# A change to a kernel

A Trainium2 kernel in raw Bass. Each change is traced through the code before it is run; then its result is given, and at the end why.

## The inputs

From the reference program:

~~~python
kernel_name = 'mk_conv_preact_d2_conv_nhwc768_r4_5d087d'
~~~

The reference program's inputs, by name, type and shape:

~~~text
x: float32 [16, 32, 32, 192]
L0_conv_w_qkv: float32 [576, 192]
L0_conv_b_qkv: float32 [576]
L0_conv_w_proj: float32 [192, 192]
L0_conv_b_proj: float32 [192]
L0_conv_rel_pos_h: float32 [63, 16]
L0_conv_rel_pos_w: float32 [63, 16]
L1_conv_registers: float32 [16, 192]
L1_conv_qkv_w: float32 [576, 192]
L1_conv_qkv_b: float32 [576]
L1_conv_out_w: float32 [192, 192]
L1_conv_out_b: float32 [192]
~~~

## The kernel

This version passes the check below. Parts that the changes do not touch are left out, as marked.

~~~python
import concourse.bass as bass
from concourse import mybir
from contextlib import ExitStack
B, H, W, C = 16, 32, 32, 192
S = H * W
NH, D = 12, 16
G, GH = 3, 4
TT = S // 128
CH = C // 2
REG = 16
KW = S + 32
WIN = 7
EPS = 1e-5
BIG = 60000.0
ROWS_MAX = (96, 112)
ROWS_LO = 96
GC = GH * D
RELS = H // 4
UNITS = (16, 9)
STEPS = (64, 34)
ITEMS = (GH * TT * 2, GH * TT)
HALF_UNITS = ((8, 16), (6, 9))
SKIP = (6, 12)
SCORES, JOBS = 3, 3
TAIL = 2
RING = 2
def is_image(image, n):
    return isinstance(image, int) and image == n
def start_row(q):
    return min(max(q - WIN // 2, 0), H - WIN)
def key_rows(qt):
    return start_row(4 * qt), start_row(4 * qt + 3) + WIN
def query_rows(kt):
    seen = [q for q in range(H) if start_row(q) <= 4 * kt + 3 and start_row(q) + WIN > 4 * kt]
    return seen[0], seen[-1] + 1
def max_jobs(layer, image, g):
    return [("max", layer, image, g, n) for n in range(ITEMS[layer] + 1)]
def rel_jobs(image, g):
    return [("rel", 0, image, g, n) for n in range(RELS)]
def stat_jobs(layer, image):
    return [("stat", layer, image, 0, n) for n in range(2)]
def among(jobs, few, at, step):
    out, before = [], 0
    for n, job in enumerate(few):
        here = int(len(jobs) * (at + n * step))
        out += jobs[before:here] + [job]
        before = here
    return out + jobs[before:]
def work(jobs):
    return sum({"rel": 12, "stat": 1, "max": (6, 4)[j[1]]}[j[0]] for j in jobs)
def spread(jobs, steps, first):
    after, at = [[] for _ in range(steps)], 0
    for k, job in enumerate(jobs):
        after[first + at * (steps - TAIL - first) // work(jobs)].append(k)
        at += work([job])
    return after
def mains(layer, image, *parts):
    steps, full = STEPS[layer], sum(parts, [])
    if len(parts) == 1:
        after = spread(full, G * steps, SKIP[layer])
    else:
        after, at = [], 0
        for g, part in enumerate(parts):
            after += [[at + k for k in ks] for ks in spread(part, steps, 0 if g else SKIP[layer])]
            at += len(part)
    for g in range(G):
        yield "main", layer, image, g, (full, after[steps * g:steps * (g + 1)])
def block_stages(i0, i1, n0):
    none = ([], [])
    coming = rel_jobs(n0, 0) + among(max_jobs(0, n0, 0), rel_jobs(n0, 1), 0.0, 1 / RELS) if n0 is not None else []
    if i0 is not None:
        coming = among(coming, stat_jobs(1, i0), 0.6, 0.1)
    first = sum((max_jobs(1, i1, g) for g in range(G)), []) if i1 is not None else []
    if i1 is not None:
        yield "prep", 1, i1, None, none
    if i0 is not None:
        last = first
        if n0 is not None:
            yield "stats", 0, n0, None, none
            last = among(first, stat_jobs(0, n0), 0.4, 0.1)
        yield from mains(0, i0, among(max_jobs(0, i0, 1), rel_jobs(i0, 2), 0.0, 1 / RELS), max_jobs(0, i0, 2), last)
        yield "out", 0, i0, None, none
    else:
        yield "jobs", 1, i1, None, (first, [list(range(len(first)))])
    if n0 is not None:
        yield "prep", 0, n0, None, none
    if i0 is not None:
        yield "stats", 1, i0, None, none
    if i1 is not None:
        yield from mains(1, i1, coming)
        yield "out", 1, i1, None, none
    else:
        yield "jobs", 0, n0, None, (coming, [list(range(len(coming)))])
def before_loop():
    coming = rel_jobs(0, 0) + max_jobs(0, 0, 0) + rel_jobs(0, 1)
    yield "stats", 0, 0, None, ([], [])
    yield "jobs", 0, 0, None, (stat_jobs(0, 0), [[0, 1]])
    yield "prep", 0, 0, None, ([], [])
    yield "jobs", 0, 0, None, (coming, [list(range(len(coming)))])
    yield from block_stages(0, None, 1)
def after_loop():
    yield from block_stages(B - 1, B - 2, None)
    yield from block_stages(None, B - 1, None)
def attention_kernel(nc, x, wqkv0, bqkv0, wo0, bo0, relh, relw, regs, wqkv1, bqkv1, wo1, bo1, out):
    F32, F16 = mybir.dt.float32, mybir.dt.float16
    ALU, ACT, AX = mybir.AluOpType, mybir.ActivationFunctionType, mybir.AxisListType
    WQKV, BQKV, WO, BO = (wqkv0, wqkv1), (bqkv0, bqkv1), (wo0, wo1), (bo0, bo1)
# ... lines 108 to 110 left out
    with ctx:
        def sb(name, shape, dt=F32):
            return ctx.enter_context(nc.sbuf_tensor(name, shape, dt))
        def sem(name):
            return ctx.enter_context(nc.semaphore(name))
        def sems(name):
            return [sem(f"{name}_l0"), sem(f"{name}_l1")]
        A0, B0, K0 = (sb(n, [128, NH, S], F16) for n in ("A0", "B0", "K0"))
        A1, K1 = sb("A1", [128, NH, S], F16), sb("K1", [128, NH, KW], F16)
        A, K = (A0, A1), (K0, K1)
        V = [sb(f"V{n}", [128, TT, NH, D + 1]) for n in range(2)]
# ... lines 122 to 130 left out
        HI = flat[:, 0:G * S // 2].bitcast(F16).rearrange("p (g n) -> p g n", g=G)
        LO = flat[:, G * S // 2:G * S].bitcast(F16).rearrange("p (g n) -> p g n", g=G)
        WT = [sb(f"WT{n}", [CH + 1, 2, 3 * C]) for n in range(2)]
        WOT = [sb(f"WOT{n}", [CH + 1, 2, C]) for n in range(2)]
        ident = sb("ident", [128, 128])
        gmat = sb("gmat", [CH, CH])
        RT = sb("RT", [32, 2, 64], F16)
        xsum = sb("xsum", [128, 2, C])
        xsq = sb("xsq", [128, C])
        onecol = sb("onecol", [128, 1])
        st = sb("st", [CH, 2, 2])
        gs = sb("gs", [CH, 2, 2])
        nrm = sb("nrm", [CH, 4, 2])
        epsc = sb("epsc", [CH, 2])
        negh = sb("negh", [CH, 2])
        scratch = sb("scratch", [CH, 3])
        negone = sb("negone", [CH, 2])
        mx = sb("mx", [128, GH * TT, 2])
        mxc = sb("mxc", [128, GH * TT])
        mrow = [sb(f"mrow{n}", [GH * TT, G, 128], F16) for n in range(2)]
        rcp = sb("rcp", [128, 2, 4, NH])
        notlo = sb("notlo", [32, 1])
        wnat = flat[0:GC, 0:9 * C].rearrange("p (m c) -> p m c", m=9)
        wonat = flat[0:GC, 9 * C:12 * C].rearrange("p (m c) -> p m c", m=3)
        rtab = flat[0:63, 12 * C:12 * C + 64].rearrange("p (k c) -> p k c", k=2)
# ... lines 156 to 158 left out
        oneh = probs[0:32, 0, :, :].bitcast(F16).rearrange("p m n -> p (m n)").rearrange("p (m n) -> p m n", m=4)
        mask = probs[0:32, 1, :, :].bitcast(F16).rearrange("p m n -> p (m n)").rearrange("p (m n) -> p m n", m=4)
        ones = x1[0:1, :, :].bitcast(F16).rearrange("p t c -> p (t c)")[:, 0:KW]
        rhi = x1[0:GC, 4, 0:48].bitcast(F16).rearrange("p (g n) -> p g n", g=G)
        regT = x1[0:CH + 1, 6:8, 0:128]
        rlo = x1[0:GC, 5, 0:48].bitcast(F16).rearrange("p (g n) -> p g n", g=G)
        P = ctx.enter_context(nc.psum_tensor("P", [128, 8, 512], F32))
        def banks(a, n, rows=128):
            return P[0:rows, a:a + n, :].rearrange("p b n -> p (b n)")
        xin_in, xres_in = sem("xin_in"), sem("xres_in")
# ... lines 169 to 171 left out
        nb_done = sems("nb_done")
        xT_done = sems("xT_done")
        xn_act, xn_dve = sems("xn_act"), sems("xn_dve")
        qk_done = sems("qk_done")
        hi_done, lo_done = sems("hi_done"), sems("lo_done")
        v_done = sems("v_done")
        vc_done = sems("vc_done")
        q_in, k_in = sems("q_in"), sems("k_in")
        rel_done, relhi_done, rello_done = sem("rel_done"), sem("relhi_done"), sem("rello_done")
        smax_done = sems("smax_done")
        smax_used = sems("smax_used")
        comb_done = sem("comb_done")
        mrow_in = [[sem(f"mrow_in{g}_l{n}") for g in range(G)] for n in range(2)]
        st_done = sems("st_done")
        p_done = sems("p_done")
        pv_done = sems("pv_done")
# ... lines 188 to 196 left out
        out_in = sem("out_in")
        PER_ITEMS = [G * (n + 1) for n in ITEMS]
        PER_STEPS = [G * n for n in STEPS]
        PER_UNITS = [G * n for n in UNITS]
        PER_Q, PER_K = (16 * 16, 12 * 16), (8 * 16, 12 * 16)
        SUM_STEPS, POOL_STEPS = 3 * TT - 2, 3 * TT - 2 + 5
        ROWS_IN = (6 + NH - 1 + 12) * 16
# ... lines 204 to 206 left out
        consts_done = sem("consts_done")
        rows_done = sem("rows_done")
        rows_in = sem("rows_in")
# ... lines 210 to 217 left out
        regkv_done = sem("regkv_done")
        dve_set = sem("dve_set")
        pool_chain = sem("pool_chain")
        block = ctx.enter_context(nc.Block())
        SETUP_LOADS = 2 * (6 + 1 + 2 + 1)
        def qk_cols(t, k):
            return t[:, 0:2 * C].rearrange("p (g k c) -> p g k c", g=G, k=2)[:, :, k, :]
        def run_stages(eng, stage):
            for s in before_loop():
                stage(*s)
            with eng.Fori(1, B - 1) as i:
                for s in block_stages(i, i - 1, i + 1):
                    stage(*s)
            for s in after_loop():
                stage(*s)
        def consumed(job):
            kind, layer, image, group, n = job
            if kind == "rel":
                return rello_done, (image * G + group) * RELS + n + 1
            if kind == "stat":
                return stat_used[layer], image * 2 + n + 1
            return smax_used[layer], image * PER_ITEMS[layer] + group * (ITEMS[layer] + 1) + n + 1
        def job_bank(at):
            return SCORES + at % JOBS
        def rel_views(at, g, n, *operands):
            heads = slice(GH * g, GH * g + GH)
            rows, cols = (P[r:r + 32, job_bank(at), :].rearrange("p (a h q) -> p a h q", a=4, h=GH) for r in (32, 64))
            yield (rows.rearrange("p a h q -> p h a q"),
                   *(t[32:64, heads, 128 * n:128 * n + 128].rearrange("p h (a q) -> p h a q", a=4) for t in operands))
            yield (cols.rearrange("p a h q -> p h q a"),
                   *(t[64:96, heads, 0:S].rearrange("p h (q w) -> p h q w", w=W)[:, :, :, 4 * n:4 * n + 4]
                     for t in operands))
        def rows_to_operands(queue, L, im, part, copies, done, take_wait=None):
            def wait(ready):
                queue.wait_ge(ready[L], im * G + G)
                if take_wait:
                    take_wait((hi_done, lo_done).index(ready))
            wait(hi_done)
            for n, (dst, r, src) in enumerate(copies):
                if src is LO and copies[n - 1][2] is HI:
                    wait(lo_done)
                for j in range(GH):
                    row = part * GC + D * j
                    queue.dma_start(dst[r:r + D, j:NH:GH, 0:S], src[row:row + D, :, :]).then_inc(done, 16)
        @block.sync
        def _(sp):
            sp.dma_start(xin[:], x_t[0]).then_inc(xin_in, 16)
            for n in range(2):
                if n:
                    sp.wait_ge(tr_done, 24)
                sp.dma_start(wnat, WQKV[n].rearrange("(m p) c -> p m c", p=GC)).then_inc(w_in[n], 16)
                sp.dma_start(wonat, WO[n].rearrange("(m p) c -> p m c", p=GC)).then_inc(w_in[n], 16)
                bias = BQKV[n].rearrange("(a n) -> a n", a=1)
                for k in range(2):
                    sp.dma_start(qk_cols(WT[n][CH:CH + 1, 1, :], k),
                                 bias[:, k * C:(k + 1) * C].rearrange("a (g c) -> a g c", g=G)).then_inc(w_in[n], 16)
                sp.dma_start(WT[n][CH:CH + 1, 1, 2 * C:3 * C], bias[:, 2 * C:3 * C]).then_inc(w_in[n], 16)
                sp.dma_start(WOT[n][CH:CH + 1, 1, :], BO[n].rearrange("(a n) -> a n", a=1)).then_inc(w_in[n], 16)
                if n == 0:
                    for k, t in enumerate((relh, relw)):
                        for half in range(2):
                            sp.dma_start(rtab[:, k, half * D:(half + 1) * D], t).then_inc(tab_in, 16)
                    sp.wait_ge(scratch_zero, 1)
                    for j in range(GH):
                        sp.dma_start(rnat[32 * j:32 * j + REG, :], regs).then_inc(tab_in, 16)
            sp.wait_ge(rows_done, 1)
            for r, n in ((32, 0), (64, 1)):
                sp.dma_start(K0[r:r + 32, :, :],
                             oneh[:, n:n + 1, :].broadcast_to((32, NH, S))).then_inc(rows_in, 16)
            for r, n in ((48, 0), (80, 1)):
                sp.dma_start(K1[r:r + 32, :, 0:S],
                             oneh[:, 2 + n:3 + n, :].broadcast_to((32, NH, S))).then_inc(rows_in, 16)
                sp.dma_start(A1[r:r + 32, :, :],
                             mask[:, n:n + 1, :].broadcast_to((32, NH, S))).then_inc(rows_in, 16)
            for h in range(NH):
                sp.dma_start(K1[112:113, h, :], ones).then_inc(rows_in if h < NH - 1 else out_in, 16)
            sp.wait_ge(regkv_done, 1)
            for r, src in ((0, rhi), (16, rlo), (32, rhi)):
                for j in range(GH):
                    sp.dma_start(K1[r:r + D, j:NH:GH, S:KW], src[D * j:D * j + D, :, :]).then_inc(rows_in, 16)
            def stage(kind, L, im, g, jobs):
                if kind == "prep":
                    rows_to_operands(sp, L, im, 0, (((A0, 0, HI), (A0, 16, HI), (B0, 0, LO), (B0, 16, LO)),
                                                    ((A1, 0, HI), (A1, 16, HI), (A1, 32, LO)))[L], q_in[L])
                for at in sum(jobs[1], []):
                    job = jobs[0][at]
                    what, layer, image, group, n = job
                    if what == "max" and n == ITEMS[layer]:
                        sp.wait_ge(*consumed(job))
                        r = ROWS_MAX[layer]
                        sp.dma_start(A[layer][r:r + 1, GH * group:GH * group + GH, :],
                                     mrow[layer][:, group, :]).then_inc(mrow_in[layer][group], 16)
                if kind == "main" and L == 0 and g == 0 and not is_image(im, B - 1):
                    sp.wait_ge(xT_done[0], im * 4 + 4)
                    sp.dma_start(xin[:], x_t[im + 1]).then_inc(xin_in, 16)
                if kind == "main" and L == 0 and g == 1:
                    if not is_image(im, 0):
                        sp.wait_ge(xT_done[1], im * 4)
                        sp.wait_ge(x1_copied, im)
                    sp.dma_start(xres[:], x_t[im]).then_inc(xres_in, 16)
                if kind == "out" and L == 1:
                    sp.wait_ge(res_done[1], im * 4 + 4)
                    sp.dma_start(out_t[im], x1[:]).then_inc(out_in, 16)
            run_stages(sp, stage)
            sp.wait_ge(out_in, 16 * B + 16)
        @block.gpsimd
        def _(pool):
            step = [0]
            def chained(ins):
                step[0] += 1
                ins.then_inc(pool_chain, 1)
                pool.wait_ge(pool_chain, step[0])
            nc.gpsimd.memset(rnat, 0.0).then_inc(scratch_zero, 1)
            nc.gpsimd.memset(negh[:], -0.5)
            nc.gpsimd.memset(epsc[:], EPS)
# ... lines 333 to 344 left out
            nc.gpsimd.memset(onecol[:], 1.0)
            nc.gpsimd.memset(negone[:], -1.0)
            chained(nc.gpsimd.memset(notlo[:], -1.0))
            chained(nc.gpsimd.memset(notlo[0:D, :], 0.0))
            chained(nc.gpsimd.memset(regT[CH:CH + 1, :, :], 0.0))
            nc.gpsimd.memset(regT[CH:CH + 1, 1, :].rearrange("p (j r) -> p j r", j=GH)[:, :, 0:REG],
                             1.0).then_inc(consts_done, 1)
            for n, v in ((0, 1.0), (1, 1.0), (2, BIG), (3, BIG)):
                chained(nc.gpsimd.memset(oneh[:, n, :], v))
                o = oneh[:, n, :].rearrange("p (a b) -> p a b", b=W)
                pat = [[-1, H], [0, W]] if n % 2 == 0 else [[0, H], [-1, W]]
                chained(nc.gpsimd.affine_select(out=o, in_=o, compare_op=ALU.is_equal, fill=0.0, base=0,
                                                pattern=pat, channel_multiplier=1))
            R = WIN // 2
            for n in range(2):
                chained(nc.gpsimd.memset(mask[:, n, :], 0.0))
                m = mask[:, n, :].rearrange("p (a b) -> p a b", b=W)
                def select(lo, hi, base, step_q, cm):
                    sub = m[:, lo:hi, :] if n == 0 else m[:, :, lo:hi]
                    pat = [[step_q, hi - lo], [0, W]] if n == 0 else [[0, H], [step_q, hi - lo]]
                    chained(nc.gpsimd.affine_select(out=sub, in_=sub, compare_op=ALU.is_ge, fill=-BIG,
                                                    base=base, pattern=pat, channel_multiplier=cm))
                select(0, R + 1, WIN - 1, 0, -1)
                select(H - R - 1, H, WIN - H, 0, 1)
                select(R + 1, H - R - 1, R - (R + 1), -1, 1)
                select(R + 1, H - R - 1, R + (R + 1), 1, -1)
            nc.gpsimd.memset(ones, 1.0).then_inc(rows_done, 1)
            def take_wait(n=2):
                nc.gpsimd.tensor_tensor(scratch[:, n:n + 1], negone[:, 0:1], negone[:, 1:2], ALU.mult)
            def statistics(L, im):
                tt, step = nc.gpsimd.tensor_tensor, [0]
                def counted(ins):
                    step[0] += 1
                    ins.then_inc(pool_steps[L], 1)
                def wait_steps():
                    pool.wait_ge(pool_steps[L], im * POOL_STEPS + step[0])
                if L == 0:
                    pool.wait_ge(xin_in, im * 16 + 16)
                else:
                    pool.wait_ge(res_done[0], im * 4 + 4)
                src = xres if L else xin
                counted(tt(xsum[:, 0, :], src[:, 0, :], src[:, 1, :], ALU.add))
                counted(tt(xsum[:, 1, :], src[:, 0, :], src[:, 0, :], ALU.mult))
                for t in range(1, TT):
                    if t > 1:
                        wait_steps()
                        counted(tt(xsum[:, 0, :], xsum[:, 0, :], src[:, t, :], ALU.add))
                    counted(tt(xsq[:], src[:, t, :], src[:, t, :], ALU.mult))
                    wait_steps()
                    counted(tt(xsum[:, 1, :], xsum[:, 1, :], xsq[:], ALU.add))
                assert step[0] == SUM_STEPS
                pool.wait_ge(stat_used[L], im * 2 + 2)
                counted(tt(nrm[:, 0, :], gs[:, :, 0], gs[:, :, 0], ALU.mult))
                wait_steps()
                counted(tt(nrm[:, 1, :], gs[:, :, 1], nrm[:, 0, :], ALU.subtract))
                wait_steps()
                counted(tt(nrm[:, 1, :], nrm[:, 1, :], epsc[:], ALU.add))
                wait_steps()
                counted(tt(nrm[:, 2, :], nrm[:, 1, :], negh[:], ALU.pow))
                wait_steps()
                counted(tt(nrm[:, 3, :], gs[:, :, 0], nrm[:, 2, :], ALU.mult))
                wait_steps()
                tt(nrm[:, 3, :], nrm[:, 3, :], negone[:], ALU.mult).then_inc(nb_done[L], 1)
                assert step[0] == POOL_STEPS
            def stage(kind, L, im, g, jobs):
                if kind == "stats":
                    statistics(L, im)
                if kind == "prep":
                    rows_to_operands(pool, L, im, 1, (((K0, 0, HI), (K0, 16, LO)),
                                                      ((K1, 0, HI), (K1, 32, HI), (K1, 16, LO)))[L], k_in[L],
                                     take_wait)
                if kind == "prep" and L == 1:
                    pool.wait_ge(res_done[0], im * 4 + 4)
                    pool.wait_ge(out_in, im * 16 + 16)
                    take_wait()
                    nc.gpsimd.tensor_copy(x1[:], xres[:]).then_inc(x1_copied, 1)
            run_stages(pool, stage)
        @block.scalar
        def _(act):
            def copy(out_, in_, scale=1.0):
                return nc.scalar.activation(out_, in_, ACT.Copy, scale=scale)
            for n in range(2):
                act.wait_ge(w_in[n], 16 * 6)
                kb = qk_cols(WT[n][CH:CH + 1, 1, :], 1)
                copy(kb, kb, D ** -0.5).then_inc(kb_done, 1)
                for t in range(24):
                    m, c = t // 2, t % 2
                    act.wait_ge(tr_done, 24 * n + t + 1)
                    if m < 6:
                        dst = qk_cols(WT[n][0:CH, c, :], m // G)[:, m % G, :]
                    elif m < 9:
                        dst = WT[n][0:CH, c, m * GC:(m + 1) * GC]
                    else:
                        dst = WOT[n][0:CH, c, (m - 9) * GC:(m - 8) * GC]
                    copy(dst, P[0:CH, t % 4, 0:GC], D ** -0.5 if m // G == 1 else 1.0).then_inc(wt_done, 1)
            prepared = []
            def stage(kind, L, im, g, jobs):
                if kind == "prep":
                    act.wait_ge(nb_done[L], im + 1)
                    for half in range(2):
                        act.wait_ge(xT_done[L], im * 4 + 2 * half + 1)
                        nc.scalar.activation(xn[0:CH, 0, 512 * half:512 * half + 512], P[0:CH, half, :], ACT.Identity,
                                             bias=nrm[:, 3, 0:1], scale=nrm[:, 2, 0:1]).then_inc(xn_act[L], 1)
                    for m, b in enumerate((6, 4, 0)):
                        act.wait_ge(qk_done[L], im * G + m + 1)
                        copy(HI[:, m, :], banks(b, 2)).then_inc(hi_done[L], 1)
                    for n, b in enumerate((2, 3, 6, 7)):
                        act.wait_ge(v_done[L], im * 4 + n + 1)
                        copy(V[L][:, 2 * n:2 * n + 2, :, 0:D],
                             P[:, b, 0:2 * C].rearrange("p (t h d) -> p t h d", t=2, h=NH)).then_inc(vc_done[L], 1)
                    prepared.append((L, im))
                if kind == "jobs":
                    for at in sum(jobs[1], []):
                        high_part(jobs[0][at], at)
                if kind == "main":
                    base, ubase = im * PER_STEPS[L] + g * STEPS[L], im * PER_UNITS[L] + g * UNITS[L]
                    step = 0
                    after = jobs[1]
                    for u in range(UNITS[L]):
                        if u >= RING or g:
                            act.wait_ge(pv_done[L], ubase + u - RING + 1)
                        for j in range(2 if L and u == 0 else GH):
                            act.wait_ge(st_done[L], base + step + 1)
                            n = 512 if L == 0 or u == 0 else W * (query_rows(u - 1)[1] - query_rows(u - 1)[0])
                            nc.scalar.activation(probs[:, (g * UNITS[L] + u) % RING, j, 0:n],
                                                 P[:, (g * STEPS[L] + step) % SCORES, 0:n],
                                                 ACT.Exp).then_inc(p_done[L], 1)
                            for at in after[step]:
                                high_part(jobs[0][at], at)
                            step += 1
                        if u == HALF_UNITS[L][0] + 1:
                            copy_out(L, im, g, ubase, 0)
                    copy_out(L, im, g, ubase, 1)
                if kind == "out":
                    for half in range(2):
                        act.wait_ge(ob_done[L], im * 2 + half + 1)
                        copy(xn[0:CH, :, half * 512:(half + 1) * 512],
                             P[0:CH, 2 * half:2 * half + 2, :]).then_inc(obc_done[L], 1)
            def high_part(job, at):
                if job[0] == "rel":
                    act.wait_ge(rel_done, consumed(job)[1])
                    for src, dst in rel_views(at, job[3], job[4], A0):
                        last = copy(dst, src)
                    last.then_inc(relhi_done, 1)
            def copy_out(L, im, g, ubase, half):
                while prepared:
                    pl, pi = prepared.pop()
                    act.wait_ge(q_in[pl], (pi + 1) * PER_Q[pl])
                    act.wait_ge(k_in[pl], (pi + 1) * PER_K[pl])
                act.wait_ge(pv_done[L], ubase + HALF_UNITS[L][half])
                copy(oraw[:, g, half * 512:(half + 1) * 512], P[:, 6 + half, :]).then_inc(o_done[L], 1)
            run_stages(act, stage)
        @block.vector
        def _(dve):
            V_ = nc.vector
# ... lines 500 to 518 left out
            dve.wait_ge(reg_done, 1)
            V_.tensor_copy(rhi, P[0:GC, 0:G, 0:32]).then_inc(reghi_done, 1)
            dve.wait_ge(reghi_done, 1)
            V_.tensor_tensor(rlo, P[0:GC, 0:G, 0:32], rhi, ALU.subtract)
            for j in range(GH):
                r = slice(32 * j, 32 * j + 32)
                last = V_.tensor_copy(vreg[r, :, 32 * j:32 * j + D],
                                      P[r, 3, 0:C].rearrange("p (g c) -> p g c", g=G)[:, :, D * j:D * j + D])
            last.then_inc(regkv_done, 1)
            def stage(kind, L, im, g, jobs):
                if kind == "prep":
                    dve.wait_ge(nb_done[L], im + 1)
                    for half in range(2):
                        dve.wait_ge(xT_done[L], im * 4 + 2 * half + 2)
                        V_.tensor_scalar(xn[0:CH, 1, 512 * half:512 * half + 512], P[0:CH, 2 + half, :],
                                         nrm[:, 2, 1:2], nrm[:, 3, 1:2], ALU.mult, ALU.add).then_inc(xn_dve[L], 1)
                    for m, b in enumerate((6, 4, 0)):
                        dve.wait_ge(hi_done[L], im * G + m + 1)
                        V_.tensor_tensor(LO[:, m, :], banks(b, 2), HI[:, m, :],
                                         ALU.subtract).then_inc(lo_done[L], 1)
                for at in sum(jobs[1], []):
                    job = jobs[0][at]
                    what, layer, image, group, n = job
                    used, value = consumed(job)
                    if what == "rel":
                        dve.wait_ge(relhi_done, value)
                        for src, low, high in rel_views(at, group, n, B0, A0):
                            last = V_.tensor_tensor(low, src, high, ALU.subtract)
                        last.then_inc(used, 1)
                        continue
                    if what == "stat":
                        dve.wait_ge(stat_done[layer], value)
                        V_.tensor_copy((st, gs)[n][:].rearrange("p a b -> p (a b)"),
                                       P[0:CH, job_bank(at), 0:4]).then_inc(used, 1)
                        continue
                    dve.wait_ge(smax_done[layer], value)
                    bank = P[:, job_bank(at), :]
                    if n == ITEMS[layer]:
                        V_.tensor_scalar(mrow[layer][:, group, :], bank[0:GH * TT, 0:128], -1.0, None,
                                         ALU.mult).then_inc(used, 1)
                    elif layer == 0:
                        V_.reduce_max(mx[:, n // 2, n % 2:n % 2 + 1], bank, AX.X).then_inc(used, 1)
                        if n == ITEMS[0] - 1:
                            dve.wait_ge(used, value)
                            V_.tensor_reduce(mxc[:], mx[:], AX.X, ALU.max).then_inc(comb_done, 1)
                    else:
                        lo, hi = key_rows(n % TT)
                        V_.reduce_max(mxc[:, n:n + 1], bank[:, 0:W * (hi - lo) + REG], AX.X).then_inc(used, 1)
                if kind == "out":
                    dve.wait_ge(pv_done[L], im * PER_UNITS[L] + PER_UNITS[L])
                    for q in range(2):
                        dve.wait_ge(ot_done[L], im * TT + 4 * q + 4)
                        src = P[:, 4 * q:4 * q + 4, 0:NH * 32].rearrange("p t (h r) -> p t h r", r=32)
                        V_.reciprocal(rcp[:, q, :, :], src[:, :, :, D]).then_inc(rcp_done[L], 1)
                        dve.wait_ge(rcp_done[L], im * 2 + q + 1)
                        V_.tensor_tensor(onorm[:, 4 * q:4 * q + 4, :].rearrange("p t (h d) -> p t h d", h=NH),
                                         src[:, :, :, 0:D],
                                         rcp[:, q, :, :].unsqueeze(3).broadcast_to((128, 4, NH, D)),
                                         ALU.mult).then_inc(on_done[L], 1)
                    acc = xres if L == 0 else x1
                    if L == 0:
                        dve.wait_ge(xres_in, im * 16 + 16)
                    else:
                        dve.wait_ge(x1_copied, im + 1)
                    for b in range(4):
                        dve.wait_ge(y_done[L], im * 4 + b + 1)
                        V_.tensor_tensor(acc[:, 2 * b:2 * b + 2, :], P[:, 4 + b, 0:2 * C].rearrange("p (t c) -> p t c", t=2),
                                         acc[:, 2 * b:2 * b + 2, :], ALU.add).then_inc(res_done[L], 1)
            run_stages(dve, stage)
        @block.tensor
        def _(pe):
            mm = nc.tensor.matmul
            def chunks(out_, lhs, rhs):
                mm(out_, lhs(CH, 0), rhs(CH, 0), start=True, stop=False)
                return mm(out_, lhs(CH + 1, 1), rhs(CH + 1, 1), start=False, stop=True)
            pe.wait_ge(consts_done, 1)
            for n in range(2):
                pe.wait_ge(w_in[n], 16 * 6)
                for t in range(24):
# ... lines 598 to 601 left out
                    nc.tensor.transpose(P[0:CH, t % 4, 0:GC], src[:, c * CH:(c + 1) * CH],
                                        ident[0:GC, 0:GC]).then_inc(tr_done, 1)
                if n == 0:
                    pe.wait_ge(tab_in, 16 * 8)
# ... lines 606 to 612 left out
            for g in range(G):
                chunks(P[0:GC, g, 0:32], lambda k, s: qk_cols(WT[1][0:k, s, :], 1)[:, g, :],
                       lambda k, s: regT[0:k, s, 0:32])
            chunks(P[:, 3, 0:C], lambda k, s: regT[0:k, s, :],
                   lambda k, s: WT[1][0:k, s, 2 * C:3 * C]).then_inc(reg_done, 1)
            pe.wait_ge(regkv_done, 1)
            pe.wait_ge(rows_in, ROWS_IN)
            pe.wait_ge(out_in, 16)
            def project(L, im):
                src = xin if L == 0 else xres
                if L == 0:
                    pe.wait_ge(xin_in, im * 16 + 16)
                else:
                    pe.wait_ge(res_done[0], im * 4 + 4)
                for half in range(2):
                    for c in range(2):
                        for t in range(4):
                            last = nc.tensor.transpose(P[0:CH, 2 * c + half, 128 * t:128 * t + 128],
                                                       src[:, 4 * half + t, c * CH:(c + 1) * CH], ident[:])
                        last.then_inc(xT_done[L], 1)
                y_read()
                for m, b in enumerate((6, 4, 0)):
                    for half in range(2):
                        if m == 0:
                            pe.wait_ge(xn_act[L], im * 2 + half + 1)
                            pe.wait_ge(xn_dve[L], im * 2 + half + 1)
                        last = chunks(P[:, b + half, :], lambda k, s: WT[L][0:k, s, 128 * m:128 * m + 128],
                                      lambda k, s: xn[0:k, s, half * 512:(half + 1) * 512])
                    last.then_inc(qk_done[L], 1)
                for n, b in enumerate((2, 3, 6, 7)):
                    if n == 2:
                        pe.wait_ge(lo_done[L], im * G + 1)
                    for t in (2 * n, 2 * n + 1):
                        last = chunks(P[:, b, (t % 2) * C:(t % 2 + 1) * C],
                                      lambda k, s: xn[0:k, s, 128 * t:128 * t + 128],
                                      lambda k, s: WT[L][0:k, s, 2 * C:3 * C])
                    last.then_inc(v_done[L], 1)
                unread_qkv.append((L, im))
            unread_y, unread_qkv = [], []
            def y_read():
                while unread_y:
                    yl, yi = unread_y.pop()
                    pe.wait_ge(res_done[yl], yi * 4 + 4)
            def banks_read(k):
                for ql, qi in unread_qkv:
                    if k == 0:
                        pe.wait_ge(lo_done[ql], qi * G + G)
                    else:
                        pe.wait_ge(vc_done[ql], qi * 4 + 2 * k)
                if k == 2:
                    unread_qkv.clear()
            def run_job(jobs, at):
# ... lines 665 to 667 left out
                if what == "stat":
                    bank = P[0:CH, job_bank(at), :]
                    if n == 0:
                        pe.wait_ge(pool_steps[layer], image * POOL_STEPS + SUM_STEPS)
                        for c in range(2):
                            for k in range(2):
                                last = mm(bank[:, 2 * c + k:2 * c + k + 1], xsum[:, k, c * CH:(c + 1) * CH],
                                          onecol[:], start=True, stop=True)
                    else:
                        pe.wait_ge(*consumed(jobs[0][at][:4] + (0,)))
                        last = mm(bank[:, 0:4], gmat[:], st[:].rearrange("p a b -> p (a b)"), start=True, stop=True)
                    last.then_inc(stat_done[layer], 1)
                    return
                if n == 0 and group == 0:
                    pe.wait_ge(q_in[layer], (image + 1) * PER_Q[layer])
                    if what == "max":
                        pe.wait_ge(k_in[layer], (image + 1) * PER_K[layer])
                if what == "rel":
                    mm(P[0:32, job_bank(at), 0:1], ident[:, 0:32], ident[:, 0:1], start=True, stop=True)
                    heads = slice(GH * group, GH * group + GH)
                    for a in range(4):
                        m = 4 * n + a
                        for q, first in ((A0, True), (B0, False)):
                            for k, rhs in enumerate((q[0:32, heads, W * m:W * m + W], q[0:32, heads, m:S:W])):
                                last = mm(P[32 + 32 * k:64 + 32 * k, job_bank(at), 128 * a:128 * a + 128],
# ... lines 693 to 695 left out
                if layer == 0 and n == 0:
                    pe.wait_ge(rello_done, (image * G + group + 1) * RELS)
                bank = P[:, job_bank(at), :]
                if n == ITEMS[layer]:
                    if layer == 0:
                        pe.wait_ge(comb_done, image * G + group + 1)
                    else:
                        pe.wait_ge(*consumed(jobs[0][at - 1]))
# ... lines 704 to 716 left out
            def jobs_read(jobs):
                if jobs[0]:
                    pe.wait_ge(*consumed(jobs[0][-1]))
            def attend(L, im, g, jobs):
# ... lines 721 to 723 left out
                R = ROWS_MAX[L] + 1
# ... lines 725 to 727 left out
                def use(u):
                    pe.wait_ge(p_done[L], base + ends[u])
                    slot = (g * UNITS[L] + u) % RING
                    if g == 0 and u == 0:
# ... lines 732 to 751 left out
                                          start=False, stop=(u == HALF_UNITS[1][half] - 1), skip_group_check=True)
                    last.then_inc(pv_done[L], 1)
                for u in range(UNITS[L]):
                    for j in range(2 if L and u == 0 else GH):
                        if step >= SCORES or g:
                            pe.wait_ge(p_done[L], base + step - SCORES + 1)
                        if g == 0 and step < 2:
                            banks_read(step)
                        bank, h = P[:, (g * STEPS[L] + step) % SCORES, :], GH * g + j
                        if L == 0:
                            half, kt = u // TT, u % TT
                            q = slice(512 * half, 512 * half + 512)
                            k = slice(128 * kt, 128 * kt + 128)
                            mm(bank, K0[0:R, h, k], A0[0:R, h, q], start=True, stop=False)
                            last = mm(bank, K0[0:ROWS_LO, h, k], B0[0:ROWS_LO, h, q], start=False, stop=True)
                        elif u == 0:
                            for jj in range(GH):
                                last = mm(bank[32 * jj:32 * jj + 32, :], K1[0:R, GH * g + jj, S:KW],
                                          A1[0:R, GH * g + jj, 512 * j:512 * j + 512], start=True, stop=True)
                        else:
                            lo, hi = (W * r for r in query_rows(u - 1))
                            last = mm(bank[:, 0:hi - lo], K1[0:R, h, 128 * (u - 1):128 * u],
                                      A1[0:R, h, lo:hi], start=True, stop=True)
                        last.then_inc(st_done[L], 1)
                        for at in after[step]:
                            run_job(jobs, at)
                        step += 1
                    ends.append(step)
                    if u:
                        use(u - 1)
                use(UNITS[L] - 1)
# ... lines 783 to 810 left out
            def stage(kind, L, im, g, jobs):
                if kind == "prep":
                    project(L, im)
                if kind == "jobs":
                    for k in range(3 if unread_qkv else 0):
                        banks_read(k)
                    for at in sum(jobs[1], []):
                        run_job(jobs, at)
                    jobs_read(jobs)
                if kind == "main":
                    attend(L, im, g, jobs)
                if kind == "out":
                    deliver(L, im)
            run_stages(pe, stage)
_INS = ["x", "L0_conv_w_qkv", "L0_conv_b_qkv", "L0_conv_w_proj", "L0_conv_b_proj", "L0_conv_rel_pos_h",
        "L0_conv_rel_pos_w", "L1_conv_registers", "L1_conv_qkv_w", "L1_conv_qkv_b", "L1_conv_out_w",
        "L1_conv_out_b"]
def kernel(**inputs):
# ... lines 829 to 834 left out
    for name in _INS:
        a = _np.ascontiguousarray(inputs[name])
        arrays[f"in_{name}_dram"] = a
        args.append(nc.dram_tensor(f"in_{name}_dram", a.shape, _mybir.dt.from_np(a.dtype), kind="ExternalInput").ap())
    out = nc.dram_tensor("out_0_dram", (B, H, W, C), _mybir.dt.float32, kind="ExternalOutput").ap()
# ... lines 840 to 843 left out
~~~

## The check

Each version is built for the chip and then run in the instruction-level simulator with its race detector on. The run must end, and the outputs must be finite and agree with the reference within bounds. A version can fail by a data race, a semaphore race, a deadlock, NaN or inf, wrong values, a read of memory that it has not written, or a refusal by the build. The simulator fills memory that was never written with NaN and refuses most reads of bytes that still belong to an earlier tile.

## Change 1, to the kernel above

~~~diff
--- before.py
+++ after.py
@@ -20,7 +20,7 @@
 STEPS = (64, 34)
 ITEMS = (GH * TT * 2, GH * TT)
 HALF_UNITS = ((8, 16), (6, 9))
-SKIP = (6, 12)
+SKIP = (6, 0)
 SCORES, JOBS = 3, 3
 TAIL = 2
 RING = 2
@@ -70,24 +70,24 @@
     coming = rel_jobs(n0, 0) + among(max_jobs(0, n0, 0), rel_jobs(n0, 1), 0.0, 1 / RELS) if n0 is not None else []
     if i0 is not None:
         coming = among(coming, stat_jobs(1, i0), 0.6, 0.1)
-    first = sum((max_jobs(1, i1, g) for g in range(G)), []) if i1 is not None else []
+    first = [max_jobs(1, i1, g) for g in range(G)] if i1 is not None else [[]]
     if i1 is not None:
         yield "prep", 1, i1, None, none
     if i0 is not None:
-        last = first
+        last = sum(first, [])
         if n0 is not None:
             yield "stats", 0, n0, None, none
-            last = among(first, stat_jobs(0, n0), 0.4, 0.1)
+            last = among(last, stat_jobs(0, n0), 0.4, 0.1)
         yield from mains(0, i0, among(max_jobs(0, i0, 1), rel_jobs(i0, 2), 0.0, 1 / RELS), max_jobs(0, i0, 2), last)
         yield "out", 0, i0, None, none
     else:
-        yield "jobs", 1, i1, None, (first, [list(range(len(first)))])
+        yield "jobs", 1, i1, None, (first[0], [list(range(len(first[0])))])
     if n0 is not None:
         yield "prep", 0, n0, None, none
     if i0 is not None:
         yield "stats", 1, i0, None, none
     if i1 is not None:
-        yield from mains(1, i1, coming)
+        yield from mains(1, i1, coming) if i0 is not None else mains(1, i1, *first[1:], [])
         yield "out", 1, i1, None, none
     else:
         yield "jobs", 0, n0, None, (coming, [list(range(len(coming)))])
@@ -143,7 +143,7 @@
         nrm = sb("nrm", [CH, 4, 2])
         epsc = sb("epsc", [CH, 2])
         negh = sb("negh", [CH, 2])
-        scratch = sb("scratch", [CH, 3])
+        scratch = sb("scratch", [CH, 5])
         negone = sb("negone", [CH, 2])
         mx = sb("mx", [128, GH * TT, 2])
         mxc = sb("mxc", [128, GH * TT])
@@ -176,7 +176,7 @@
         hi_done, lo_done = sems("hi_done"), sems("lo_done")
         v_done = sems("v_done")
         vc_done = sems("vc_done")
-        q_in, k_in = sems("q_in"), sems("k_in")
+        q_in, k_in = ([[sem(f"{n}_l{m}_set{k}") for k in range(2)] for m in range(2)] for n in ("q_in", "k_in"))
         rel_done, relhi_done, rello_done = sem("rel_done"), sem("relhi_done"), sem("rello_done")
         smax_done = sems("smax_done")
         smax_used = sems("smax_used")
@@ -248,17 +248,20 @@
                    *(t[64:96, heads, 0:S].rearrange("p h (q w) -> p h q w", w=W)[:, :, :, 4 * n:4 * n + 4]
                      for t in operands))
         def rows_to_operands(queue, L, im, part, copies, done, take_wait=None):
-            def wait(ready):
-                queue.wait_ge(ready[L], im * G + G)
+            def wait(ready, groups):
+                queue.wait_ge(ready[L], im * G + groups)
                 if take_wait:
-                    take_wait((hi_done, lo_done).index(ready))
-            wait(hi_done)
-            for n, (dst, r, src) in enumerate(copies):
-                if src is LO and copies[n - 1][2] is HI:
-                    wait(lo_done)
-                for j in range(GH):
-                    row = part * GC + D * j
-                    queue.dma_start(dst[r:r + D, j:NH:GH, 0:S], src[row:row + D, :, :]).then_inc(done, 16)
+                    take_wait((hi_done, lo_done).index(ready) + (0 if groups == 1 else 2))
+            for k, (lo, hi) in enumerate(((0, 1), (1, G))):
+                for n, (dst, r, src) in enumerate(copies):
+                    if n == 0:
+                        wait(hi_done, hi)
+                    elif src is LO and copies[n - 1][2] is HI:
+                        wait(lo_done, hi)
+                    for j in range(GH):
+                        row = part * GC + D * j
+                        queue.dma_start(dst[r:r + D, GH * lo + j:GH * hi:GH, 0:S],
+                                        src[row:row + D, lo:hi, :]).then_inc(done[k], 16)
         @block.sync
         def _(sp):
             sp.dma_start(xin[:], x_t[0]).then_inc(xin_in, 16)
@@ -280,25 +283,28 @@
                     sp.wait_ge(scratch_zero, 1)
                     for j in range(GH):
                         sp.dma_start(rnat[32 * j:32 * j + REG, :], regs).then_inc(tab_in, 16)
-            sp.wait_ge(rows_done, 1)
-            for r, n in ((32, 0), (64, 1)):
-                sp.dma_start(K0[r:r + 32, :, :],
-                             oneh[:, n:n + 1, :].broadcast_to((32, NH, S))).then_inc(rows_in, 16)
-            for r, n in ((48, 0), (80, 1)):
-                sp.dma_start(K1[r:r + 32, :, 0:S],
-                             oneh[:, 2 + n:3 + n, :].broadcast_to((32, NH, S))).then_inc(rows_in, 16)
-                sp.dma_start(A1[r:r + 32, :, :],
-                             mask[:, n:n + 1, :].broadcast_to((32, NH, S))).then_inc(rows_in, 16)
-            for h in range(NH):
-                sp.dma_start(K1[112:113, h, :], ones).then_inc(rows_in if h < NH - 1 else out_in, 16)
-            sp.wait_ge(regkv_done, 1)
-            for r, src in ((0, rhi), (16, rlo), (32, rhi)):
-                for j in range(GH):
-                    sp.dma_start(K1[r:r + D, j:NH:GH, S:KW], src[D * j:D * j + D, :, :]).then_inc(rows_in, 16)
+            def static_rows():
+                sp.wait_ge(rows_done, 1)
+                for r, n in ((32, 0), (64, 1)):
+                    sp.dma_start(K0[r:r + 32, :, :],
+                                 oneh[:, n:n + 1, :].broadcast_to((32, NH, S))).then_inc(rows_in, 16)
+                for r, n in ((48, 0), (80, 1)):
+                    sp.dma_start(K1[r:r + 32, :, 0:S],
+                                 oneh[:, 2 + n:3 + n, :].broadcast_to((32, NH, S))).then_inc(rows_in, 16)
+                    sp.dma_start(A1[r:r + 32, :, :],
+                                 mask[:, n:n + 1, :].broadcast_to((32, NH, S))).then_inc(rows_in, 16)
+                for h in range(NH):
+                    sp.dma_start(K1[112:113, h, :], ones).then_inc(rows_in if h < NH - 1 else out_in, 16)
+                sp.wait_ge(regkv_done, 1)
+                for r, src in ((0, rhi), (16, rlo), (32, rhi)):
+                    for j in range(GH):
+                        sp.dma_start(K1[r:r + D, j:NH:GH, S:KW], src[D * j:D * j + D, :, :]).then_inc(rows_in, 16)
             def stage(kind, L, im, g, jobs):
                 if kind == "prep":
                     rows_to_operands(sp, L, im, 0, (((A0, 0, HI), (A0, 16, HI), (B0, 0, LO), (B0, 16, LO)),
                                                     ((A1, 0, HI), (A1, 16, HI), (A1, 32, LO)))[L], q_in[L])
+                    if L == 0 and is_image(im, 0):
+                        static_rows()
                 for at in sum(jobs[1], []):
                     job = jobs[0][at]
                     what, layer, image, group, n = job
@@ -349,27 +355,30 @@
             chained(nc.gpsimd.memset(regT[CH:CH + 1, :, :], 0.0))
             nc.gpsimd.memset(regT[CH:CH + 1, 1, :].rearrange("p (j r) -> p j r", j=GH)[:, :, 0:REG],
                              1.0).then_inc(consts_done, 1)
-            for n, v in ((0, 1.0), (1, 1.0), (2, BIG), (3, BIG)):
-                chained(nc.gpsimd.memset(oneh[:, n, :], v))
-                o = oneh[:, n, :].rearrange("p (a b) -> p a b", b=W)
-                pat = [[-1, H], [0, W]] if n % 2 == 0 else [[0, H], [-1, W]]
-                chained(nc.gpsimd.affine_select(out=o, in_=o, compare_op=ALU.is_equal, fill=0.0, base=0,
-                                                pattern=pat, channel_multiplier=1))
-            R = WIN // 2
-            for n in range(2):
-                chained(nc.gpsimd.memset(mask[:, n, :], 0.0))
-                m = mask[:, n, :].rearrange("p (a b) -> p a b", b=W)
-                def select(lo, hi, base, step_q, cm):
-                    sub = m[:, lo:hi, :] if n == 0 else m[:, :, lo:hi]
-                    pat = [[step_q, hi - lo], [0, W]] if n == 0 else [[0, H], [step_q, hi - lo]]
-                    chained(nc.gpsimd.affine_select(out=sub, in_=sub, compare_op=ALU.is_ge, fill=-BIG,
-                                                    base=base, pattern=pat, channel_multiplier=cm))
-                select(0, R + 1, WIN - 1, 0, -1)
-                select(H - R - 1, H, WIN - H, 0, 1)
-                select(R + 1, H - R - 1, R - (R + 1), -1, 1)
-                select(R + 1, H - R - 1, R + (R + 1), 1, -1)
-            nc.gpsimd.memset(ones, 1.0).then_inc(rows_done, 1)
-            def take_wait(n=2):
+            pool.wait_ge(consts_done, 1)
+            def static_rows():
+                for n, v in ((0, 1.0), (1, 1.0), (2, BIG), (3, BIG)):
+                    chained(nc.gpsimd.memset(oneh[:, n, :], v))
+                    o = oneh[:, n, :].rearrange("p (a b) -> p a b", b=W)
+                    pat = [[-1, H], [0, W]] if n % 2 == 0 else [[0, H], [-1, W]]
+                    chained(nc.gpsimd.affine_select(out=o, in_=o, compare_op=ALU.is_equal, fill=0.0, base=0,
+                                                    pattern=pat, channel_multiplier=1))
+                R = WIN // 2
+                for n in range(2):
+                    chained(nc.gpsimd.memset(mask[:, n, :], 0.0))
+                    m = mask[:, n, :].rearrange("p (a b) -> p a b", b=W)
+                    def select(lo, hi, base, step_q, cm):
+                        sub = m[:, lo:hi, :] if n == 0 else m[:, :, lo:hi]
+                        pat = [[step_q, hi - lo], [0, W]] if n == 0 else [[0, H], [step_q, hi - lo]]
+                        chained(nc.gpsimd.affine_select(out=sub, in_=sub, compare_op=ALU.is_ge, fill=-BIG,
+                                                        base=base, pattern=pat, channel_multiplier=cm))
+                    select(0, R + 1, WIN - 1, 0, -1)
+                    select(H - R - 1, H, WIN - H, 0, 1)
+                    select(R + 1, H - R - 1, R - (R + 1), -1, 1)
+                    select(R + 1, H - R - 1, R + (R + 1), 1, -1)
+                nc.gpsimd.memset(ones, 1.0).then_inc(rows_done, 1)
+                pool.wait_ge(rows_done, 1)
+            def take_wait(n=4):
                 nc.gpsimd.tensor_tensor(scratch[:, n:n + 1], negone[:, 0:1], negone[:, 1:2], ALU.mult)
             def statistics(L, im):
                 tt, step = nc.gpsimd.tensor_tensor, [0]
@@ -409,6 +418,8 @@
             def stage(kind, L, im, g, jobs):
                 if kind == "stats":
                     statistics(L, im)
+                    if L == 0 and is_image(im, 0):
+                        static_rows()
                 if kind == "prep":
                     rows_to_operands(pool, L, im, 1, (((K0, 0, HI), (K0, 16, LO)),
                                                       ((K1, 0, HI), (K1, 32, HI), (K1, 16, LO)))[L], k_in[L],
@@ -456,6 +467,7 @@
                 if kind == "jobs":
                     for at in sum(jobs[1], []):
                         high_part(jobs[0][at], at)
+                    rows_moved()
                 if kind == "main":
                     base, ubase = im * PER_STEPS[L] + g * STEPS[L], im * PER_UNITS[L] + g * UNITS[L]
                     step = 0
@@ -486,11 +498,14 @@
                     for src, dst in rel_views(at, job[3], job[4], A0):
                         last = copy(dst, src)
                     last.then_inc(relhi_done, 1)
-            def copy_out(L, im, g, ubase, half):
+            def rows_moved():
                 while prepared:
                     pl, pi = prepared.pop()
-                    act.wait_ge(q_in[pl], (pi + 1) * PER_Q[pl])
-                    act.wait_ge(k_in[pl], (pi + 1) * PER_K[pl])
+                    for k in range(2):
+                        act.wait_ge(q_in[pl][k], (pi + 1) * PER_Q[pl])
+                        act.wait_ge(k_in[pl][k], (pi + 1) * PER_K[pl])
+            def copy_out(L, im, g, ubase, half):
+                rows_moved()
                 act.wait_ge(pv_done[L], ubase + HALF_UNITS[L][half])
                 copy(oraw[:, g, half * 512:(half + 1) * 512], P[:, 6 + half, :]).then_inc(o_done[L], 1)
             run_stages(act, stage)
@@ -616,8 +631,6 @@
             chunks(P[:, 3, 0:C], lambda k, s: regT[0:k, s, :],
                    lambda k, s: WT[1][0:k, s, 2 * C:3 * C]).then_inc(reg_done, 1)
             pe.wait_ge(regkv_done, 1)
-            pe.wait_ge(rows_in, ROWS_IN)
-            pe.wait_ge(out_in, 16)
             def project(L, im):
                 src = xin if L == 0 else xres
                 if L == 0:
@@ -678,10 +691,13 @@
                         last = mm(bank[:, 0:4], gmat[:], st[:].rearrange("p a b -> p (a b)"), start=True, stop=True)
                     last.then_inc(stat_done[layer], 1)
                     return
-                if n == 0 and group == 0:
-                    pe.wait_ge(q_in[layer], (image + 1) * PER_Q[layer])
+                if n == 0 and group < 2:
+                    pe.wait_ge(q_in[layer][group], (image + 1) * PER_Q[layer])
                     if what == "max":
-                        pe.wait_ge(k_in[layer], (image + 1) * PER_K[layer])
+                        pe.wait_ge(k_in[layer][group], (image + 1) * PER_K[layer])
+                    if what == "max" and layer == 0 and is_image(image, 0):
+                        pe.wait_ge(rows_in, ROWS_IN)
+                        pe.wait_ge(out_in, 16)
                 if what == "rel":
                     mm(P[0:32, job_bank(at), 0:1], ident[:, 0:32], ident[:, 0:1], start=True, stop=True)
                     heads = slice(GH * group, GH * group + GH)
@@ -755,8 +771,8 @@
                     for j in range(2 if L and u == 0 else GH):
                         if step >= SCORES or g:
                             pe.wait_ge(p_done[L], base + step - SCORES + 1)
-                        if g == 0 and step < 2:
-                            banks_read(step)
+                        if g == 0 and step == 0:
+                            banks_read(0)
                         bank, h = P[:, (g * STEPS[L] + step) % SCORES, :], GH * g + j
                         if L == 0:
                             half, kt = u // TT, u % TT
@@ -773,6 +789,8 @@
                             last = mm(bank[:, 0:hi - lo], K1[0:R, h, 128 * (u - 1):128 * u],
                                       A1[0:R, h, lo:hi], start=True, stop=True)
                         last.then_inc(st_done[L], 1)
+                        if g == 0 and step == 0:
+                            banks_read(1)
                         for at in after[step]:
                             run_job(jobs, at)
                         step += 1
~~~

### Trace

1. The diff in order.
- `SKIP[1]` 12→0: layer-1 mains start their side jobs at step 0.
- `block_stages`: `first` becomes a list per group. The final block runs `first[0]` in "jobs" and `first[1]`, `first[2]`, `[]` inside the three mains.
- `scratch` 3→5 columns.
- `q_in`, `k_in` become two semaphores per layer (head sets 0–3 and 4–11).
- `rows_to_operands` moves group 0, then groups 1–2.
- SP and Pool: constant rows for K0, K1, A1 move into `static_rows`, run at image 0; a Pool wait on `consts_done` is added.
- ACT: `rows_moved` is split out and also called in "jobs".
- PE: start-up waits on `rows_in`/`out_in` move to the first layer-0 max job; q/k waits are per set; `banks_read(1)` moves after the step-0 score.

2. Generators. For `block_stages(0, None, 1)`, `first = [[]]`, so `last` starts as `[]`, and the `else` using `first[0]` is skipped because `i0` is 0. For `(None, B-1, None)`, "jobs" has 13 jobs (12 + 1) and `mains(1, 15, first[1], first[2], [])` gives 26 jobs. `spread(part, 34, 0)` yields 34 lists for each group, the empty part included: its division sits inside the loop and is never reached. `at` is 0, 13, 26, so the slices are correct. The conditional after `yield from` picks one generator. Closed.

3. Final block data. Does group 1's maximum land before attend g=1? Its jobs are issued during main g=0; SP handles `what == "max" and n == ITEMS[layer]` in that same stage and has no other wait there. The row DMA writes A1 row 112, heads 4–7, while g=0 reads heads 0–3. The `mrow_in` wait in attend is left out. `mxc` is shared by groups, but DVE reads the final job's bank (after `smax_done`) before group 2's first reduce. Job banks restart at 3; `jobs_read` has waited for the last consumed job, and DVE handles them in order.

4. Set split shapes. For k=0, `dst[r:r+D, j:4:4]` is one head and `src[..., 0:1, :]` one group. For k=1, `4+j:12:4` is two heads, `src[..., 1:3, :]` two groups. Shapes agree. Counts per set: layer 0 q 4 copies × 4 = 16 DMAs, k 2×4 = 8; layer 1 both 3×4 = 12. These equal `PER_Q = (256, 192)` and `PER_K = (128, 192)` per semaphore. Both sets increment by full totals per image.

5. Can set 0 move stale data? It waits `hi_done >= im*G+1`, the copy of m=0, and before LO `lo_done >= im*G+1`. HI[:,0] and LO[:,0] are exactly what is read. Set 1 waits for 3. `n == 0` renews the HI wait on the second pass. WAR on A/K: `qk_done` for m=0 comes after the earlier attend matmuls on PE, which complete in program order per the Trainium skill's TensorE page. So set 0 is as protected as set 1.

6. Who waits before reading? Layer-0 jobs start with rel g0 (q set 0), then rel g1 at position 0 of `among` (q set 1), then max g0 (q, k set 0). Max g1 in main g=0 waits for q, k set 1. Rel g2 may precede max g1 but reads only q, whose set 1 rel g1 already waited for. Max g2 follows max g1. Layer 1 runs g0, g1, g2. Every group is covered, including attend, whose own group's max job came earlier.

7. Could a set's count be met by another image's DMAs? The next image's DMAs need the next `hi_done`, from ACT, which in `rows_moved` waited for both sets of both queues first. For image 1, "jobs" in `block_stages(0, None, 1)` empties `prepared` before the loop, so loop code starts with an empty list and waits correctly for each traced prep. HI/LO overwrites follow those waits too. In the last block, `rows_moved` in "jobs" waits while PE proceeds with set 0; the DMAs depend only on HI/LO, already produced in prep.

8. PSUM at `SKIP[1]=0`. After project, banks 0,1,4,5 and the first use of 6,7 are read by DVE at `lo_done`; 2,3 at `vc_done >= qi*4+2`; 6,7 again at +4. Step 0 writes bank 0 after `banks_read(0)`. Then `banks_read(1)` precedes the first job, which may use bank 3, and precedes step 2's bank 2. Step 1 uses bank 1, closed by `lo_done`. `use` is partly left out; it is first called after unit 1's steps and its `g == 0 and u == 0` branch is untouched. In "jobs" all three levels are waited for. Does the wait hang? ACT's V copies precede its main, and PE finished `v_done` in project. No cycle.

9. A rel job at step 0 blocks PE on q_in. SP issues those DMAs from prep, needing only ACT and DVE prep output. The stat jobs for layer 1 at 0.6 need `statistics(1, i0)`, after Pool's prep of layer 0 and `res_done[0]`, finished in "out". No cycle.

10. Start-up cycle? Pool: statistics(0,0) waits for `stat_used`, i.e. PE stat jobs then DVE; PE no longer waits for `rows_in` first, so they run. Then Pool static rows, `rows_done`, prep. SP prep waits HI/LO, then `rows_done` and `regkv_done` (DVE setup). PE's max g0 waits `rows_in` at `(6+11+12)*16` = 464: 2+4 broadcasts, 11 ones, 12 register copies. The twelfth ones row goes to `out_in`, 16. All are issued before SP's first mrow DMA. Closed, subject to hidden DVE and PE setup lines, which the diff leaves untouched.

11. Overlap in moved rows. K0 rows 32–95 are disjoint from prep rows 0–31. Rel jobs before the wait read A0/B0 and RT, not K0. `oneh`/`mask` live in `probs`; ACT's first Exp follows `st_done`, after PE's `rows_in` wait. `ones`, `rhi`, `rlo` live in x1, in t 0–2, 4 and 5; Pool's copy into x1 waits `res_done[0]`, downstream of the same wait. K1's readers come later on PE. The first out store increments `out_in` after PE's wait for 16.

12. Statistics now reads `epsc`, `negh`, `negone` without the long chain between. The Trainium skill warns that Pool instructions are no barrier between Q7 cores, but these operands stay on their own partitions, and `pool.wait_ge(consts_done, 1)` plus earlier `chained` waits follow the memsets. `static_rows` ends with `pool.wait_ge(rows_done, 1)`.

13. `take_wait` columns: 0,1 for set 0, 2,3 for set 1, 4 default; width 5 fits. `scratch` grows 8 bytes a partition and semaphores by four; the SBUF total cannot be formed from the printed lines.

14. Weighing: no fault found. The riskiest new access is a side job's write to bank 3 at layer-1 step 0, closed by `banks_read(1)` before the jobs; next is the late static rows, closed by the `rows_in` and `out_in` waits at the first max job. Residual risk is in unseen setup lines. The forecast is a pass.

Verdict before the run: it passes the check (chance of passing: 83 in 100).

### Result

The version passed the check.

## Why change 1 passed

A near version failed with a data race:

~~~text
RaceCondition: Serialization hazard (Pool instruction with Q7 core 0 writing SBUF partitions 96-111 then Pool instruction with Q7 core 6 writing SBUF partitions 96-111): the earlier instruction is Pool instruction #21 and engine Pool is only synchronized with Pool instructions through #20 when the current instruction issues; two Q7 cores both reading, or both writing, the same 16 SBUF partitions at the same time can corrupt data and hang the Pool engine (seen on trn2 hardware). Make the Pool engine wait for the earlier instruction's completion before it issues the current one.
Earlier instruction:
[cut]
~~~

From that version to this one (the hunks that bear on the fault; 4 others are left out):

~~~diff
--- before.py
+++ after.py
@@ -353,4 +356,5 @@
             nc.gpsimd.memset(regT[CH:CH + 1, 1, :].rearrange("p (j r) -> p j r", j=GH)[:, :, 0:REG],
                              1.0).then_inc(consts_done, 1)
+            pool.wait_ge(consts_done, 1)
             def static_rows():
                 for n, v in ((0, 1.0), (1, 1.0), (2, BIG), (3, BIG)):
~~~

The fragile place is the Pool engine's move from its constants to `statistics`. `CH` is 96, so the memset of `regT[CH:CH + 1, 1, :]` starts at partition 96. Counted from that start, Q7 core 0 writes the group 96-111. `xsum` spans 128 partitions from 0, so core 6 writes the same group in the first `counted(tt(xsum[:, 0, :], ...))`.

The message states the deciding rule: two cores must not both write the same 16 partitions at once, so Pool must wait for the earlier completion before it issues. The Trainium skill supports the premise that consecutive Pool instructions are not a barrier between cores.

In the near version the long block of `chained` selects already sat in a function called after `statistics`. Pool did not wait on the unchained `consts_done` memset; only PE did. The message fits: synchronized through #20 (likely the chained `regT` memset), conflict with #21 (likely the `consts_done` memset), then a 128-partition write, likely the first `xsum` add.

`pool.wait_ge(consts_done, 1)` closes this. In the original kernel the `chained` `oneh` and `mask` instructions stood between the two and supplied the waits.

On a chip. No chip run of this version is shown, and a pass in the simulator leaves that open.

The trace in hindsight. The forecast was right. Step 12 decided it in part: it cites `pool.wait_ge(consts_done, 1)`, but only to protect `epsc`, `negh` and `negone`. It clears those as operands that "stay on their own partitions" and does not reach the `regT` write at partition 96 against `xsum`.

Step 2 is false: "13 jobs (12 + 1)", "26 jobs" and "`at` is 0, 13, 26". `GH * TT` is 4 × 8 = 32, so there are 33 jobs, then 66, with `at` 0, 33, 66.

Step 6's "then rel g1 at position 0" fails for image 0: `before_loop` puts `max_jobs(0, 0, 0)` before `rel_jobs(0, 1)`; the set waits still cover it.

Steps 3, 8 and 10 lean on left-out lines; the pass settles those doubts for the simulator only.

To carry over. When a block of chained Pool instructions moves away, check whether an unchained write starting at a nonzero partition now precedes a Pool instruction with another start. Count the Q7 cores from each operand's start, and look for a wait on the first write's completion.
